# A change to a kernel

A Trainium2 kernel in raw Bass. Each change is traced through the code before it is run; then its result is given, and at the end why.

## The inputs

From the reference program:

~~~python
kernel_name = 'mk_gnn_preln_d4_gnn_r8_22ed6f'
~~~

The reference program's inputs, by name, type and shape:

~~~text
x: float32 [6250, 64]
src: int32 [200000]
dst: int32 [200000]
edge_attr_16: float32 [200000, 16]
edge_attr_8: float32 [200000, 8]
edge_weight: float32 [200000]
L0_gnn_W: float32 [3, 64, 64]
L0_gnn_b: float32 [3, 64]
L1_gnn_W1: float32 [64, 80]
L1_gnn_W2: float32 [64, 64]
L1_gnn_att_l: float32 [64]
L1_gnn_att_r: float32 [64]
L1_gnn_bias: float32 [64]
L1_gnn_ln_gamma: float32 [64]
L1_gnn_ln_beta: float32 [64]
L2_gnn_W1: float32 [136, 64]
L2_gnn_b1: float32 [64]
L2_gnn_W2: float32 [64, 64]
L2_gnn_b2: float32 [64]
L3_gnn_W: float32 [64, 64]
L3_gnn_attn_l: float32 [64]
L3_gnn_attn_r: float32 [64]
L3_gnn_bias: float32 [64]
~~~

## The kernel

This version passes the check below. Parts that the changes do not touch are left out, as marked.

~~~python
import math
from contextlib import ExitStack
import numpy as np
import concourse.bass as bass
from concourse import mybir
F32 = mybir.dt.float32
I32 = mybir.dt.int32
BF16 = mybir.dt.bfloat16
ALU = mybir.AluOpType
ACT = mybir.ActivationFunctionType
AX = mybir.AxisListType
P = 128
N_NODES = 6250
N_EDGES = 200000
D = 64
LAYERS = 3
D16, D8 = 16, 8
T = -(-N_NODES // P)
TP = -(-T // 4) * 4
NB = T + 1
KC = -(-N_EDGES // (P * 32)) * 32
SLAB = 16
GE = 2 * P
BODY = 16
LAG = 8
NG = -(-((N_EDGES + T * (GE - 1)) // GE) // BODY) * BODY
PLACED = [2, 3, 5, 9, 15, 15]
ACT_BINS = 28
PACK = 40
NS = 1680
SCHED = 7
PAY = 32
NO_DST = 8192
W_AT, SRC_AT, DST_AT, E16_AT, E8_AT = 0, 1, 2, 3, 19
ROW = D + 1
ITER = NG // BODY
# ... lines 37 to 45 stand in the diff
BIG = 2.0 ** 100
START = 2.0 ** 90
MAX_NORM = 1.0 - 0.004
ATANH_MAX = math.atanh(MAX_NORM)
LN_EPS = 1e-5
assert STEPS_N % 2 == 1 and 2 * ITER * PIECE == 2 * NG
assert max(PLACED) * 2 * SLAB <= 512 and sum(PLACED) * 2 * SLAB == KC and NS % PACK == 0 and (NS // PACK) % 2 == 0 and KC % (2 * SLAB) == 0
assert NS * P >= NG * GE + P * KC - N_EDGES + GE and P * SCHED >= NG + BODY
C_ID, C_TRI, C_IOTA, C_ONE, C_BIN, C_GRP = 0, P, 2 * P, 3 * P, 4 * P, 4 * P + NB
C_PAD = C_GRP + SCHED
C_MID = C_PAD + PAD_TILES
C_ROW = C_MID + NB
# ... lines 58 to 61 left out
def need(eng, sem, value):
    if isinstance(value, int) and value <= 0:
        return
    eng.wait_ge(sem, value)
class Own:
    def __init__(self, eng, sem):
        self.eng, self.sem, self.n = eng, sem, 0
    def wait(self):
        need(self.eng, self.sem, self.n)
    def count(self, instruction):
        instruction.then_inc(self.sem, 1)
        self.n = self.n + 1
def build(nc, d, out):
    with ExitStack() as ctx:
        def sb(name, shape, dt=F32):
            return ctx.enter_context(nc.sbuf_tensor(name, shape, dt))
        def sem(name):
            return ctx.enter_context(nc.semaphore(name))
# ... lines 80 to 82 left out
        Y = sb("Y", [P, TP, ROW])
        ACC = sb("ACC", [P, TP, ROW])
# ... lines 85 to 90 left out
        SRC = sb("SRC", [P, 2 * NG + 2 * BODY], I32)
# ... lines 92 to 113 left out
        sums = sb("sums", [P, NB])
        before = U[:, :, :].rearrange("p t c -> p (t c)")[:, 0:SCHED * T].rearrange("p (j t) -> p j t", t=T)
        sched_f = sb("sched_f", [P, SCHED])
        sched_i = sb("sched_i", [P, SCHED], I32)
        sched = sb("sched", [1, P * SCHED + LAG], I32)
        const = sb("const", [P, C_ALL])
        ident, tri = const[:, C_ID:C_ID + P], const[:, C_TRI:C_TRI + P]
        iota, ones = const[:, C_IOTA:C_IOTA + P], const[:, C_ONE:C_ONE + P]
        bins, groups = const[:, C_BIN:C_BIN + NB], const[:, C_GRP:C_GRP + SCHED]
        pad_nodes = const[:, C_PAD:C_PAD + PAD_TILES]
        mids = const[:, C_MID:C_MID + NB]
        own_row = const[:, C_ROW:C_ROW + 1]
# ... lines 126 to 129 left out
        W0P = sb("W0P", [P, LAYERS, 2, ROW])
# ... lines 131 to 147 left out
        OHT = sb("OHT", [P, 8, GE], BF16)
        ut = OHT[:, :, :].rearrange("p r e -> p (r e)").bitcast(F32).rearrange("p (b e) -> p b e", b=4)
        idx = sb("idx", [P, 2, BODY], I32)
        G = sb("G", [P, 2 * BODY, ROW])
        OH = sb("OH", [P, 8, 2, P])
        OHB = sb("OHB", [P, 8, 2, P], BF16)
        EL = sb("EL", [P, 8, 2])
        E8S = sb("E8S", [P, 8, P], BF16)
        small_ring = {n: sb("r_" + n, [P, 8]) for n in ("negm", "dm", "corr", "gm", "a1", "a2", "rest")}
        V = sb("V", [P, 4, 2, P])
        negm_lo = sb("negm_lo", [P, 8], BF16)
        RES = sb("RES", [P, LAG + NG + BODY])
        RESw = sb("RESw", [P, BODY + LAG])
# ... lines 161 to 163 left out
        oh_flat = OH[:, :, :, :].rearrange("p q s c -> p (q s c)")
        H = oh_flat[:, 0:4 * 2 * D].rearrange("p (r s c) -> p r s c", s=2, c=D)
        RB = oh_flat[:, 8 * D:8 * D + 4 * 3 * ROW].bitcast(BF16).rearrange("p (r s k c) -> p r s k c", s=2, k=3, c=ROW)
        ZR = sb("ZR", [P, 4, 2, ROW])
        v_flat = V[:, :, :, :].rearrange("p r s c -> p (r s c)")
        gid = v_flat[:, 0:NG]
        E8P = v_flat.bitcast(BF16).rearrange("p (g k c) -> p g k c", k=8, c=2 * D8)
        e8_flat = v_flat.bitcast(BF16).rearrange("p (g c) -> p g c", c=P)
        e8_rest = prod16
        we_f, we_rest = oh_flat[:, 0:P].rearrange("p (h c) -> p h c", h=2), oh_flat[:, P:2 * P]
        we_parts = oh_flat[:, 2 * P:4 * P].bitcast(BF16).rearrange("p (k c) -> p k c", c=P)
# ... lines 175 to 186 stand in the diff
        bank = [ctx.enter_context(nc.psum_tensor(f"bank{i}", [P, 512], F32)) for i in range(8)]
        ps_x = [bank[0], bank[1]]
        ps_m = [bank[2], bank[7]]
        ps_e = [bank[3], bank[4]]
# ... lines 191 to 198 stand in the diff
        sched_d = nc.dram_tensor("sched_d", (P * SCHED,), I32).ap()
        s_const, s_w, s_x, s_dst = sem("s_const"), sem("s_w"), sem("s_x"), sem("s_dst")
        first_rows = sem("first_rows")
        s_gid, win_done = sem("s_gid"), sem("win_done")
        fill_made, filled = sem("fill_made"), sem("filled")
        dve_done = sem("dve_done")
        counted, prefixes = sem("counted"), sem("prefixes")
        bucket_made, signs_summed = sem("bucket_made"), sem("signs_summed")
        sched_made, sched_stored, sched_loaded = sem("sched_made"), sem("sched_stored"), sem("sched_loaded")
        pos_made = sem("pos_made")
        slab_in = [sem("slab_in0"), sem("slab_in1")]
        scattered = [sem("scattered0"), sem("scattered1")]
        pack_in = [sem("pack_in0"), sem("pack_in1")]
        unpacked = sem("unpacked")
        w_small = sem("w_small")
        fn_arg, fn_res = sem("fn_arg"), sem("fn_res")
        mm_src, tr_ready = sem("mm_src"), sem("tr_ready")
        blocks_made = sem("blocks_made")
        ut_ready, y_ready, y_copied = sem("ut_ready"), sem("y_ready"), sem("y_copied")
        table_made, table_stored = sem("table_made"), sem("table_stored")
        idx_ready = [sem("idx_ready0"), sem("idx_ready1")]
        gathered = [[sem(f"gathered{h}_{q}") for q in range(BODY)] for h in range(2)]
        go = sem("go")
        oh_ready, el_ready, x_ready = sem("oh_ready"), sem("el_ready"), sem("x_ready")
        mt_ready, v_ready, of_edge = sem("mt_ready"), sem("v_ready"), sem("of_edge")
        a_done, b_done, e_done, h_done = sem("a_done"), sem("b_done"), sem("e_done"), sem("h_done")
        rest_done, split_done = sem("rest_done"), sem("split_done")
        shift_ready, arg_ready, p_ready = sem("shift_ready"), sem("arg_ready"), sem("p_ready")
        zr_ready, agg_ready, acc_done = sem("zr_ready"), sem("agg_ready"), sem("acc_done")
# ... lines 228 to 234 stand in the diff
        SLOPES = {3: 0.01, 5: 0.2}
        SHARED = {3: 0, 4: NG, 5: 2 * NG}
        WINDOWS = {3: 0, 4: 2 * ITER + 1, 5: 3 * ITER + 1}
        def fetched(n):
            return BODY - ON_CHIP // 2 if PLAN[n][0] == GCN else BODY
        def landed(n):
            return 32 * ITER * (n % LAYERS)
        def upper(word):
            return word.bitcast(BF16)[:, 1:2]
        def steps(eng, body, lag):
            for u in range(BODY):
                body(u, 0)
            with eng.Fori(1, ITER) as i:
                body(None, i)
            for u in range(lag):
                body(u, ITER)
# ... lines 251 to 254 left out
        def _(sp):
# ... lines 256 to 274 left out
            for to, what in small_loads:
                sp.dma_start(to, what).then_inc(s_w, 16)
            sp.dma_start(gid, d["group_ids"]).then_inc(s_gid, 16)
            sp.dma_start(X[:, 0:T, :], d["x"]).then_inc(s_x, 16)
# ... lines 279 to 284 left out
            sp.dma_start(sched[0:1, LAG:LAG + P * SCHED], sched_d.rearrange("(a n) -> a n", a=1)).then_inc(sched_loaded, 16)
# ... lines 286 to 289 left out
            for j in range(len(PLACED)):
                sp.wait_ge(pos_made, j + 1)
                with sp.Fori(max(sum(PLACED[:j]), 1), sum(PLACED[:j + 1])) as i:
# ... lines 293 to 308 left out
            for n in range(PASSES):
# ... lines 310 to 321 left out
                if n == 0:
                    fetch(AHEAD)
                    with sp.Fori(1, ITER - AHEAD) as i:
                        fetch(i + AHEAD)
                        indices(i)
                    with sp.Fori(ITER - AHEAD, ITER) as i:
                        indices(i)
                    continue
                with sp.Fori(1, ITER) as i:
# ... lines 331 to 337 left out
        def _(pool):
            pool.wait_ge(filled, 16 * (NS // PACK))
            with pool.Fori(0, KC // (2 * SLAB)) as i:
# ... lines 341 to 347 left out
            for n, (kind, kb) in enumerate(PLAN):
                used, before_n, each, late = {GCN: (agg_ready, n * NG, 1, 0), ATT: (zr_ready, kb, 1, 0),
                                              MLP: (h_done, kb, 3, 2)}[kind]
                pool.wait_ge(table_stored, 16 * (n + 1))
                def gathers(i):
                    for h in range(2):
                        pool.wait_ge(idx_ready[h], i * 16 + 16 * (n * ITER + 1))
                        for q in range(BODY // 2 * h, min(BODY // 2 * (h + 1), fetched(n))):
                            need(pool, used, i * (BODY * each) + ((before_n + q - BODY + 1) * each - late))
                            pool.sem_inc(go, 1)
                            for c in range(2):
                                j = 2 * q - BODY * h + c
                                pool.indirect_dma_start(
                                    out=G[:, 2 * q + c, :], out_offset=None, in_=table,
# ... lines 362 to 364 left out
                with pool.Fori(1, ITER) as i:
                    gathers(i)
        @block.vector
        def _(v):
# ... lines 369 to 377 left out
            def wide(tile):
                return tile[:, :].unsqueeze(2).to_broadcast([P, TP, D])
            def row_of(r):
                return rows[:, r, :].unsqueeze(1).to_broadcast([P, TP, D])
            A, R = small["arg"], small["res"]
            def reduce64(to, what):
                own.wait()
                own.count(v.tensor_reduce(to, what, AX.X, ALU.add))
            def tt(to, a, b, op):
                own.wait()
                own.count(v.tensor_tensor(to, a, b, op))
            def ts(to, a, s1, s2, op0, op1=ALU.bypass):
                own.wait()
                own.count(v.tensor_scalar(to, a, s1, s2, op0, op1))
            def stt(to, a, s, b, op0, op1):
                own.wait()
                own.count(v.scalar_tensor_tensor(to, a, s, b, op0, op1))
            def recip(to, a):
                own.wait()
                own.count(v.reciprocal(to, a))
            def move(to, a):
                return v.tensor_scalar(to, a, 1.0, None, ALU.mult)
# ... lines 400 to 406 left out
            for k in range(PAD_TILES):
                to = fill[:, k:PACK:PAD_TILES, SRC_AT].bitcast(I32)
                own.count(v.tensor_copy(to, pad_nodes[:, k:k + 1].to_broadcast([P, len(range(k, PACK, PAD_TILES))])))
            own.wait()
            v.memset(fill[:, :, DST_AT:DST_AT + 1].bitcast(I32), NO_DST).then_inc(fill_made, 1)
            own.count(v.memset(X[:, T:TP, :], 0.0))
            own.count(v.memset(sched[:, :], 0))
            own.count(v.memset(SRC[:, 2 * NG:], 0))
            own.count(v.memset(rank, 0.0))
            own.count(v.tensor_copy(iota_b[:, :], iota))
            own.count(v.tensor_copy(ident_b[:, :], ident))
# ... lines 418 to 420 left out
            v.tensor_scalar(bucket, pos_hi, float(T), None, ALU.min).then_inc(bucket_made, 1)
# ... lines 422 to 424 left out
            with v.Fori(0, low) as b:
                own.n = b + at0
                own.wait()
                own.count(v.tensor_scalar(mask, bucket, bins[:, bass.ds(b, 1)], 0.0, ALU.is_equal, ALU.add,
# ... lines 429 to 431 left out
            tt(cnt[:, low:NB], sums[:, low:NB], sums[:, low - 1:NB - 1], ALU.subtract)
# ... lines 433 to 444 left out
            own.count(v.tensor_tensor_scan(cum[:, :], ones[:, 0:NB], grp[:, :], 0.0, ALU.mult, ALU.add))
# ... lines 446 to 448 left out
            tt(before[:, :, :], cum[:, 0:T].unsqueeze(1).to_broadcast([P, SCHED, T]),
               groups.unsqueeze(2).to_broadcast([P, SCHED, T]), ALU.is_le)
            reduce64(sched_f[:, :], before[:, :, :])
            own.wait()
            v.tensor_scalar(sched_i[:, :], sched_f[:, :], float(T - 1), None, ALU.min).then_inc(sched_made, 1)
            v.memset(itmp[:, :, :], 0).then_inc(sched_made, 1)
            c1 = 0
            for units in PLACED:
                c0, c1 = c1, c1 + units * 2 * SLAB
                here = slice(c0, c1)
                ps_mask, ps_scan = bank[3][:, 0:c1 - c0], bank[4][:, 0:c1 - c0]
                at0 = own.n
                with v.Fori(0, NB) as b:
                    own.n = b * 5 + at0
                    one, carry = bins[:, bass.ds(b, 1)], base[:, bass.ds(b, 1)]
                    ts(ps_mask, bucket[:, here], one, None, ALU.is_equal)
                    own.wait()
                    own.count(v.tensor_tensor_scan(ps_scan, ones[:, 0:1].to_broadcast([P, c1 - c0]), ps_mask,
# ... lines 467 to 484 left out
            first = RES[:, LAG:LAG + NG]
            with v.Fori(0, T) as b:
                own.n = b + at0
                stt(first, gid, cum[:, bass.ds(b, 1)], first, ALU.is_equal, ALU.max)
            own.n = at0 + T
            own.wait()
            own.count(v.memset(RES[:, LAG:LAG + 1], 1.0))
# ... lines 492 to 505 left out
            reduce64(we_low[:, 1:2], ident[:, P - 2 * D8:P])
# ... lines 507 to 527 left out
            tt(HB[:, :, :], rows[:, 0:LAYERS, :], h_["norm"][:, :].unsqueeze(2).to_broadcast([P, LAYERS, D]), ALU.mult)
# ... lines 529 to 533 left out
            def norm_to(to, what):
# ... lines 535 to 538 left out
                own.count(v.tensor_copy(to, nodes(R)))
            def standardize(to, what):
                reduce64(nodes(small["a"]), what)
                ts(nodes(small["a"]), nodes(small["a"]), 1.0 / D, None, ALU.mult)
                tt(to, what, wide(small["a"]), ALU.subtract)
                tt(Z[:, :, :], to, to, ALU.mult)
# ... lines 545 to 548 left out
                tt(to, to, wide(small["a"]), ALU.mult)
# ... lines 550 to 565 left out
            def scaled(to, got, at):
                n = to.shape[-1]
                return v.tensor_tensor(to, got, small["a"][:, at].unsqueeze(2).to_broadcast([P, 4, n]), ALU.mult)
# ... lines 569 to 577 left out
            def tiles_of(i, tregs):
                v.load(tregs, sched[0:1, bass.ds(i * BODY, BODY + LAG)] if not isinstance(i, int)
                       else sched[0:1, i * BODY:(i + 1) * BODY + LAG])
                return [v.snap(r, min_val=0, max_val=T - 1) for r in tregs]
            def run_pass(n, tregs):
                kind, kb = PLAN[n]
                gb = n * NG
                att = kind == ATT
# ... lines 586 to 588 left out
                def weighted_one_hot(g, q):
                    need(v, agg_ready, g + (gb - 7))
                    for c in range(2):
                        at = bass.ds(g * 2 + c, 1)
                        o = v.tensor_scalar(OH[:, q, c, :], iota, DL[:, at], W[:, at], ALU.is_equal, ALU.mult)
                    o.then_inc(oh_ready, 1)
                def one_hot(g, u, q):
# ... lines 596 to 600 left out
                    v.tensor_tensor(OHB[:, q, :, :], iota_b[:, :].unsqueeze(1).to_broadcast([P, 2, P]),
                                    DLw[:, 2 * u:2 * u + 2].unsqueeze(2).to_broadcast([P, 2, P]),
                                    ALU.not_equal if att else ALU.is_equal).then_inc(oh_ready, 1)
                def own_scores(g, q, r):
# ... lines 605 to 607 left out
                    v.tensor_tensor(EL[:, r, :], G[:, 2 * q:2 * q + 2, D], EAV[:, bass.ds(g * 2, 2)],
                                    ALU.add).then_inc(el_ready, 1)
                def attributes(g, u, r):
                    need(v, mt_ready, g + (eb - 7))
                    move(E8S[:, r, :], e8_flat[:, u, :]).then_inc(el_ready, 1)
                def choose(i):
                    need(v, code_spread, i + n * (ITER + 1))
                    at = i * (2 * BODY) + (2 * BODY - ON_CHIP)
                    move(chosen[:, :], SRC[:, ds(at, ON_CHIP)]).then_inc(chosen_ready, 1)
                def tile_hots(i, u):
                    j = i * T + n * ITER * T
# ... lines 619 to 624 stand in the diff
                    v.wait_ge(tile_used, i * T + (n * ITER * T + T))
                    need(v, agg_ready, i * BODY + gb)
                    for k in range(ON_CHIP // 2):
                        q = BODY - ON_CHIP // 2 + k
                        got = ps_rows[k][:, 0:6 * D].rearrange("p (s k c) -> p s c k", s=2, k=3)
                        v.tensor_reduce(G[:, 2 * q:2 * q + 2, 0:D], got, AX.X, ALU.add).then_inc(taken[k], 1)
                def need_rows(g, q):
                    v.wait_ge(gathered[n // LAYERS][q], (g - q) * (32 // BODY) + (landed(n) + 32))
                def group_max(g, r, t):
                    m0 = g * 3 + 3 * kb
# ... lines 635 to 645 left out
                def shift(g, r, u):
                    b0 = g * 3 + 3 * kb
                    negm, rest1 = sr["negm"][:, r:r + 1], sr["rest"][:, r:r + 1]
                    last, first = sr["negm"][:, (r - 1) % 8:(r - 1) % 8 + 1], RESw[:, u + LAG:u + LAG + 1]
# ... lines 650 to 663 left out
                def exponents(g, q, r):
                    e0 = g * 2 + 2 * kb
                    el = EL[:, r, :] if n == 3 else G[:, 2 * q:2 * q + 2, D]
# ... lines 667 to 677 left out
                def weigh(g, q, r):
                    v.wait_ge(p_ready, g + (kb + 1))
                    v.tensor_tensor(ZR[:, r % 4, :, 0:D], G[:, 2 * q:2 * q + 2, 0:D],
                                    ZR[:, r % 4, :, D].unsqueeze(2).to_broadcast([P, 2, D]), ALU.mult).then_inc(zr_ready, 1)
                def hidden(g, q, r):
# ... lines 683 to 686 left out
                    v.tensor_tensor(H[:, r, :, :], ps_e[r % 2][:, 0:2 * D].rearrange("p (s c) -> p s c", s=2),
                                    G[:, 2 * q:2 * q + 2, 0:D], ALU.add).then_inc(h_done, 1)
# ... lines 689 to 698 left out
                    v.wait_ge(h_done, g * 3 + (3 * kb + 3))
                    v.tensor_copy(RB[:, r, :, 1, 0:D], H[:, r, :, :]).then_inc(rest_done, 1)
                    yield
                    v.wait_ge(rest_done, g + (kb + 1))
                    v.tensor_tensor(RB[:, r, :, 2, 0:D], H[:, r, :, :], RB[:, r, :, 1, 0:D],
                                    ALU.subtract).then_inc(r_ready, 1)
                    yield
                def add_up(g, r, t):
                    v.wait_ge(agg_ready, g + (gb + 1))
                    need(v, acc_done, g + gb)
# ... lines 709 to 715 stand in the diff
                        return
# ... lines 717 to 723 stand in the diff
                    g = i * BODY + u
                    def go_on(stage):
                        next(stage, None)
                    if kind == MLP:
                        first = hidden(g - 4, (u - 4) % BODY, (u - 4) % 4) if live(4) else iter(())
                        second = rest(g - 5, (u - 5) % 4) if live(5) else iter(())
                        go_on(second)
                        go_on(first)
                        if live(0):
                            one_hot(g, u, u % 8)
                        go_on(second)
                        go_on(first)
                        if live(lag):
                            add_up(g - lag, (u - lag) % 8, t[u - lag + LAG])
                        if live(0):
# ... lines 739 to 741 left out
                    if att:
                        largest = group_max(g - 2, (u - 2) % 8, t[u - 2 + LAG]) if live(2) else iter(())
                        running = shift(g - 3, (u - 3) % 8, u - 3) if live(3) else iter(())
                        edges = exponents(g - 5, (u - 5) % BODY, (u - 5) % 8) if live(5) else iter(())
                        go_on(edges)
                        go_on(running)
                        if live(0):
# ... lines 749 to 752 left out
                        if live(lag):
                            add_up(g - lag, (u - lag) % 8, t[u - lag + LAG])
                        go_on(edges)
                        go_on(running)
                        go_on(largest)
                        if live(6):
                            weigh(g - 6, (u - 6) % BODY, (u - 6) % 8)
                        go_on(largest)
                        if live(0) and n == 3:
                            own_scores(g, u, u % 8)
                        go_on(largest)
                        return
# ... lines 765 to 771 stand in the diff
                    if live(lag):
                        add_up(g - lag, (u - lag) % 8, t[u - lag + LAG])
                def split_attributes(i):
                    need(v, el_ready, i * BODY + eb)
                    raw = EA8[:, bass.ds(i * (2 * BODY), 2 * BODY), :].rearrange("p (g s) c -> p g (s c)", s=2)
                    three = [P, BODY, 3, 2 * D8]
                    first, second, last = E8P[:, :, 0:6:2, :], E8P[:, :, 1:6:2, :], E8P[:, :, 6:8, :]
                    e0 = i * 4 + 1
                    v.tensor_copy(first, raw.unsqueeze(2).to_broadcast(three)).then_inc(split_done, 1)
                    v.wait_ge(split_done, e0)
                    v.tensor_tensor(e8_rest[:, :, :], raw, E8P[:, :, 0, :], ALU.subtract).then_inc(split_done, 1)
                    v.wait_ge(split_done, e0 + 1)
                    v.tensor_copy(second, e8_rest[:, :, :].unsqueeze(2).to_broadcast(three)).then_inc(split_done, 1)
                    v.wait_ge(split_done, e0 + 2)
                    v.tensor_tensor(last, e8_rest[:, :, :].unsqueeze(2).to_broadcast([P, BODY, 2, 2 * D8]),
                                    E8P[:, :, 1, :].unsqueeze(2).to_broadcast([P, BODY, 2, 2 * D8]),
                                    ALU.subtract).then_inc(split_done, 1)
                    v.wait_ge(split_done, e0 + 3)
                def windows(i):
                    if kind == GCN:
                        return
                    last = isinstance(i, int) and i == ITER
                    need(v, oh_ready, i * BODY + gb)
                    if not last:
                        if kind == MLP:
                            split_attributes(i)
                        move(DLw[:, :], DL[:, bass.ds(i * (2 * BODY), 2 * BODY)]).then_inc(win_done, 1)
                    if att:
                        need(v, shift_ready, i * BODY + (kb - 3) if not isinstance(i, int) or i > 0 else kb)
                        move(RESw[:, :], RES[:, bass.ds(i * BODY, BODY + LAG)]).then_inc(win_done, 1)
                    v.wait_ge(win_done, i * (2 if att else 1) + (WINDOWS[n] + (0 if last else 1) + (1 if att else 0)))
                def body(u, i):
                    if u is None:
# ... lines 805 to 813 left out
                if kind == GCN:
                    choose(0)
                clear_sums()
                if n > 0:
                    steps(v, body, lag)
                    v.wait_ge(acc_done, gb + NG)
# ... lines 820 to 824 left out
                with v.Fori(1, ITER - AHEAD) as i:
# ... lines 826 to 828 left out
                own.n = at0 + 16 * (ITER - AHEAD - 1)
                with v.Fori(ITER - AHEAD, ITER) as i:
                    body(None, i)
                for u in range(lag):
                    body(u, ITER)
                v.wait_ge(acc_done, gb + NG)
                v.wait_ge(unpacked, 2 * ITER + 1)
                own.wait()
            def three_parts(parts, what, rest):
                own.wait()
                own.count(v.tensor_copy(parts[0], what))
                tt(rest, what, parts[0], ALU.subtract)
                own.wait()
                own.count(v.tensor_copy(parts[1], rest))
                tt(parts[2], rest, parts[1], ALU.subtract)
            v.wait_ge(sched_loaded, 16)
            v.wait_ge(s_x, 16)
            tregs = [v.alloc_register(f"tile{j}") for j in range(BODY + LAG)]
# ... lines 847 to 851 left out
            def layer_factors(layer, ss):
# ... lines 853 to 857 left out
                ask(v.tensor_tensor(nodes(A), e_, s_, ALU.mult) if layer else v.tensor_copy(nodes(A), e_))
# ... lines 859 to 862 left out
                y2 = hb_small["y2"][:, layer:layer + 1]
# ... lines 864 to 905 left out
            def layer_rows(layer, y):
                hb = HB[:, layer, :].unsqueeze(1).to_broadcast([P, TP, D])
                tt(Z[:, :, :], wide(small["r"]), hb, ALU.mult)
                tt(y, y, wide(small["q"]), ALU.mult)
# ... lines 910 to 921 left out
            def unpack(j):
                for h in range(2):
# ... lines 924 to 931 left out
                    tt(prod16[:, :, :], buf[:, :, E16_AT:E16_AT + D16],
                       ve[:, :].unsqueeze(1).to_broadcast([P, PIECE, D16]), ALU.mult)
# ... lines 934 to 946 left out
            own.count(v.memset(Y[:, :, D:ROW], 0.0))
            for layer in range(LAYERS):
                if layer:
# ... lines 950 to 958 left out
                    layer_factors(layer, args3[:, 2, :])
                    layer_rows(layer, Y[:, :, 0:D]).then_inc(table_made, 1)
# ... lines 961 to 963 left out
                v.wait_ge(table_made, layer + 1)
                three_parts([table_parts[:, :, k, :] for k in range(3)], Y[:, :, 0:D], sums_of)
                run_pass(layer, tregs)
                if layer + 1 < LAYERS:
# ... lines 968 to 970 left out
                if layer + 1 < LAYERS:
# ... lines 972 to 988 left out
            tt(U[:, :, :], U[:, :, :], wide(small["a"]), ALU.mult)
            tt(X[:, :, :], X[:, :, :], U[:, :, :], ALU.add)
            def centre_and_start():
                reduce64(nodes(small["a"]), X[:, :, :])
                ts(nodes(small["a"]), nodes(small["a"]), 1.0 / D, None, ALU.mult)
                tt(U[:, :, :], X[:, :, :], wide(small["a"]), ALU.subtract)
# ... lines 995 to 1000 left out
            def attention(n):
                def take(at, got):
                    own.count(v.tensor_tensor(small["er"][:, at], got[:, :, ROW], small["a"][:, at], ALU.mult))
                    return scaled(Y[:, at, :], got[:, :, 0:ROW], at)
# ... lines 1005 to 1007 left out
                v.memset(Y[:, T:TP, D:ROW], NO_SCORE).then_inc(table_made, 1)
# ... lines 1009 to 1013 left out
                tt(U[:, :, :], ACC[:, :, 0:D], wide(small["c"]), ALU.mult)
# ... lines 1015 to 1028 left out
            own.count(v.memset(RB[:, :, :, 0, D:ROW], 1.0))
# ... lines 1030 to 1034 left out
            tt(Z[:, :, :], ACC[:, :, D:ROW].to_broadcast([P, TP, D]), row_of(B_B2), ALU.mult)
# ... lines 1036 to 1042 left out
        def _(a):
            served = [0]
            A, R = small["arg"], small["res"]
            def serve(func, to, arg, scale=1.0):
                served[0] += 1
                a.wait_ge(fn_arg, served[0])
                a.activation(to, arg, func, scale=scale).then_inc(fn_res, 1)
# ... lines 1050 to 1067 left out
            def rows_evicted(y, squares):
                def evict(at, got):
                    a.activation(y[:, at, 0:D], got[:, :, 0:D], ACT.Copy)
                    a.activation(dot[:, at], got[:, :, D], ACT.Copy)
                    return a.activation(squares[:, at, 0:D], got[:, :, 0:D], ACT.Square)
                return evict
            def node_transposes(m, func):
                for i in range(STEPS_N):
# ... lines 1076 to 1078 left out
                    if func == ACT.Relu and i == 2:
                        nodes_fn(ACT.Sqrt)
            def transposed_one_hot(g, r, eb, used, ub, scale, bias):
                a.wait_ge(mt_ready, g + (eb + 1))
                need(a, used, g + (ub - 7))
                return a.activation(OHT[:, r, :], ps_m[r % 2][:, 0:GE], ACT.Identity, scale=scale, bias=bias)
            def att_pass(n):
                kb, eb = PLAN[n][1], SHARED[n]
                sr = small_ring
                def weights(g, r):
                    a.wait_ge(arg_ready, g + (kb + 1))
                    a.wait_ge(shift_ready, g + (kb + 1))
                    need(a, agg_ready, g + (n * NG - 3))
                    need(a, acc_done, g + (n * NG - 7))
                    a.activation(ZR[:, r % 4, :, D], arg_[:, r, :], ACT.Exp)
                    a.activation(sr["corr"][:, r:r + 1], sr["dm"][:, r:r + 1], ACT.Exp, scale=-1.0).then_inc(p_ready, 1)
                def matrices(g, q16, q, r):
                    a.wait_ge(oh_ready, g + (n * NG + 1))
                    need(a, agg_ready, g + (n * NG - 7))
                    a.activation(OH[:, q, :, :], OHB[:, q, :, :], ACT.Identity, scale=-1.0, bias=ones[:, 0:1])
# ... lines 1099 to 1103 left out
                    for c in range(2):
                        o = a.activation(V[:, r % 4, c, :], OHB[:, q, c, :], ACT.Identity, scale=-BIG,
                                         bias=EL[:, r, c:c + 1] if n == 3 else G[:, 2 * q16 + c, D:ROW])
                    o.then_inc(v_ready, 1)
                    transposed_one_hot(g, r, eb, of_edge, kb, -1.0, ones[:, 0:1]).then_inc(oht_ready, 1)
                def body(u, i):
                    for u in range(BODY) if u is None else [u]:
                        if not isinstance(i, int) or 0 <= BODY * i + u - 1 < NG:
                            matrices(i * BODY + (u - 1), (u - 1) % BODY, (u - 1) % 8, (u - 1) % 8)
                        if not isinstance(i, int) or 0 <= BODY * i + u - 5 < NG:
                            weights(i * BODY + (u - 5), (u - 5) % 8)
                steps(a, body, 5)
            def mlp_pass(n):
                kb, eb = PLAN[n][1], SHARED[n]
                def transposed(g, r):
                    transposed_one_hot(g, r, eb, pre_ready, kb, 1.0, 0.0)
                    need(a, pre_ready, g + (kb - 3))
                    a.activation(E8T[:, r % 4, :], ps_m[r % 2][:, GE:GE + P], ACT.Copy).then_inc(oht_ready, 1)
                def body(u, i):
                    for u in range(BODY) if u is None else [u]:
# ... lines 1124 to 1137 stand in the diff
                b = NB - ACT_BINS - 1 + j
                need(a, signs_summed, j - 1)
                a.activation(signs[:, j % 2, :], bucket, ACT.Sign, scale=-1.0, bias=mids[:, b:b + 1],
                             accum_out=sums[:, b:b + 1]).then_inc(signs_summed, 1)
            serve(ACT.Sqrt, hb_small["r"][:, :], hb_small["arg"][:, :])
            serve(ACT.Tanh, hb_small["t"][:, :], hb_small["norm"][:, :])
            nodes_fn(ACT.Sqrt)
            nodes_fn(ACT.Sqrt)
            for layer in range(LAYERS):
                if layer:
                    node_product(layer, ROW, rows_evicted(Y, U), {}, ACT.Relu)
                    serve(ACT.Sqrt, res3[:, :, :], args3[:, :, :])
                else:
                    node_product(0, ROW, rows_evicted(ACC, Z), {})
                    nodes_fn(ACT.Sqrt)
# ... lines 1153 to 1159 stand in the diff
            att_pass(3)
            nodes_fn(ACT.Sqrt)
            node_transposes(4, ACT.Relu)
            mlp_pass(4)
            node_transposes(5, ACT.Copy)
            node_transposes(6, ACT.Relu)
            att_pass(5)
        @block.tensor
        def _(pe):
            pe.wait_ge(s_const, 16)
            pe.wait_ge(counted, 1)
            pe.matmul(ps_x[0][:, 0:NB], tri, cnt[:, :], start=True, stop=True)
            pe.matmul(ps_x[0][:, NB:2 * NB], ones, cnt[:, :], start=True, stop=True).then_inc(prefixes, 1)
            pe.wait_ge(s_w, 16 * N_SMALL)
            pe.matmul(ps_x[1][:, 0:1], W1_1s[:, :, :].rearrange("p h c -> p (h c)"), att_l[:, :], start=True, stop=True)
            pe.matmul(ps_x[1][:, 8:8 + D16], att_l[:, :].to_broadcast([D, P]), W1_1[:, D:D + D16], start=True, stop=True)
            pe.matmul(ps_x[1][:, 32:34], W3T[:, :, :].rearrange("p h c -> p (h c)"), att3[:, :], start=True,
                      stop=True).then_inc(w_small, 1)
            def node_product(m, weight, n, source=U):
                def transposed(i, b):
                    need(pe, ut_ready, STEPS_N * m + i - 1)
                    for k in range(2):
                        pair = source[:, 4 * i + 2 * k:4 * i + 2 * k + 2, :].rearrange("p t c -> p (t c)")
                        o = pe.matmul(ps_tt[b][:, k * P:(k + 1) * P], pair, ident, start=True, stop=True)
                    o.then_inc(tr_ready, 1)
                def products(i, b):
                    pe.wait_ge(ut_ready, STEPS_N * m + i + 1)
                    need(pe, y_copied, STEPS_N * m + i - 1)
                    for k in range(2):
                        o = pe.matmul(ps_ty[b][:, 2 * k * n:2 * (k + 1) * n], ut[:, b, k * P:(k + 1) * P], weight,
                                      start=True, stop=True)
                    o.then_inc(y_ready, 1)
                pe.wait_ge(mm_src, m + 1)
                transposed(0, 0)
                for i in range(STEPS_N):
# ... lines 1195 to 1204 stand in the diff
            def gcn_pass(n):
                def spread(i):
# ... lines 1207 to 1213 stand in the diff
                    if u == 0:
# ... lines 1215 to 1221 stand in the diff
                                          table_parts[:, tile, :, :].rearrange("p k c -> p (k c)"),
                                          start=tile == 0 and c % 2 == 0, stop=tile == T - 1 and c % 2 == 1)
                        o.then_inc(tile_used, 1)
                spread(0)
                def body(u, i):
# ... lines 1227 to 1240 stand in the diff
                        else sched[0:1, i * BODY:(i + 1) * BODY + LAG])
                return [pe.snap(r, min_val=0, max_val=T - 1) for r in tregs]
            def with_tiles(step):
                def body(u, i):
                    if u is None:
                        t = tiles_of(i)
                        for u in range(BODY):
                            step(u, i, t)
                    else:
                        if u == 0:
# ... lines 1251 to 1253 left out
            def transposes(g, q, r, n):
                pe.wait_ge(oh_ready, g + (n * NG + 1))
                need(pe, oht_ready, g + (SHARED[n] - 1))
                for c in range(2):
                    o = pe.matmul(ps_m[r % 2][:, c * P:(c + 1) * P], OHB[:, q, c, :], ident_b[:, :], start=True, stop=True)
                return o
            def att_pass(n):
                kb, eb = PLAN[n][1], SHARED[n]
                def matrix(g, r):
                    pe.wait_ge(v_ready, g + (kb + 1))
                    need(pe, a_done, g * 3 + (3 * kb - 5))
                    for c in range(2):
                        o = pe.transpose(ps_x[r % 2][:, c * P:(c + 1) * P], V[:, r % 4, c, :], ident)
                    o.then_inc(x_ready, 1)
                def to_edges(g, r, t):
# ... lines 1269 to 1272 left out
                    for c in range(2):
                        one = OHT[:, r, c * P:(c + 1) * P]
# ... lines 1275 to 1280 left out
                    o.then_inc(of_edge, 1)
                def step(u, i, t):
                    def live(back):
                        return not isinstance(i, int) or 0 <= BODY * i + u - back < NG
                    g = i * BODY + u
                    if live(4):
                        to_edges(g - 4, (u - 4) % 8, t[u - 4 + LAG])
                    if live(2):
                        matrix(g - 2, (u - 2) % 8)
                    if live(1):
                        transposes(g - 1, (u - 1) % 8, (u - 1) % 8, n).then_inc(mt_ready, 1)
# ... lines 1292 to 1298 stand in the diff
                def attributes(g, r):
                    pe.wait_ge(el_ready, g + (eb + 1))
                    pe.matmul(ps_m[r % 2][:, GE:GE + P], E8S[:, r, :], ident_b[:, :], start=True, stop=True).then_inc(mt_ready, 1)
                def products(g, r, t):
                    pe.wait_ge(oht_ready, g + (eb + 1))
                    need(pe, h_done, g * 3 + (3 * kb - 5))
                    pe.matmul(ps_e[r % 2][:, 0:2 * D], E8T[:, r % 4, :], WE[:, :], start=True, stop=False)
                    for c in range(2):
                        for k in range(3):
                            o = pe.matmul(ps_e[r % 2][:, c * D:(c + 1) * D], OHT[:, r, c * P:(c + 1) * P],
                                          Z3[k][:, bass.ds(t, 1), :].rearrange("p a c -> p (a c)"),
                                          start=False, stop=c == 1 and k == 2)
                    o.then_inc(pre_ready, 1)
                def part_sums(g, q, r):
                    pe.wait_ge(r_ready, g + (kb + 1))
                    need(pe, acc_done, g + (n * NG - 1))
                    for c in range(2):
                        for k in range(3):
                            w = ROW if k == 0 else D
                            o = pe.matmul(ps_a[r % 2][:, 0:w], OHB[:, q, c, :], RB[:, r % 4, c, k, 0:w],
                                          start=c == 0 and k == 0, stop=c == 1 and k == 2)
                    o.then_inc(agg_ready, 1)
                def step(u, i, t):
                    def live(back):
                        return not isinstance(i, int) or 0 <= BODY * i + u - back < NG
                    g = i * BODY + u
                    if live(3):
                        products(g - 3, (u - 3) % 8, t[u - 3 + LAG])
                    if live(1):
                        transposes(g - 1, (u - 1) % 8, (u - 1) % 8, n)
                        attributes(g - 1, (u - 1) % 8)
                    if live(6):
# ... lines 1331 to 1333 left out
            tregs = [pe.alloc_register(f"tile{j}") for j in range(BODY + LAG)]
# ... lines 1335 to 1337 left out
            for layer in range(LAYERS):
                node_product(layer, pair_of(W0P[:, layer, :, :]), ROW, sums_of if layer else U)
                gcn_pass(layer)
# ... lines 1341 to 1347 left out
def constants():
    c = np.zeros((P, C_ALL), np.float32)
    c[:, C_ID:C_ID + P] = np.eye(P)
    c[:, C_TRI:C_TRI + P] = np.triu(np.ones((P, P)), 1)
# ... lines 1352 to 1355 left out
    c[:, C_PAD:C_PAD + PAD_TILES] = np.arange(T * P, TP * P).reshape(PAD_TILES, P).T
# ... lines 1357 to 1359 left out
def kernel(x, src, dst, edge_attr_16, edge_attr_8, edge_weight, L0_gnn_W, L0_gnn_b, L1_gnn_W1, L1_gnn_W2,
# ... lines 1361 to 1364 left out
    (x, src, dst, ea16, ea8, ew, w0, b0, w1_1, w1_2, al, ar, bias, gamma, beta, w2_1, b1, w2_2, b2, w3, al3, ar3,
# ... lines 1366 to 1371 left out
    payload[N_EDGES:, SRC_AT] = T * P + np.arange(P * KC - N_EDGES) % (PAD_TILES * P)
# ... lines 1373 to 1377 left out
    xp = np.zeros((T * P, D), np.float32)
    xp[:N_NODES] = x
    stacked = np.concatenate([b0, np.stack([bias, gamma, beta, b1, b2, bias3])])
    arrays = {
        "constants": constants(),
        "group_ids": np.broadcast_to(np.arange(NG, dtype=np.float32), (P, NG)),
        "payload": payload.view(np.float32).reshape(P, KC, PAY),
        "dst": payload[:, DST_AT].reshape(P, KC),
        "x": xp.reshape(T, P, D).transpose(1, 0, 2),
        "rows_b": np.broadcast_to(stacked, (P, N_ROWS, D)),
        "w0t": w0.transpose(2, 0, 1),
        "w1_1": w1_1, "att_l": al[:, None], "att_r": ar[:, None], "w1_2t": w1_2.T,
        "w2_1": w2_1, "w2_2": w2_2,
        "w3": w3, "w3t": w3.T, "att3": np.stack([al3, ar3], 1),
# ... lines 1392 to 1394 left out
    d = {k: nc.dram_tensor("in_" + k, v.shape, mybir.dt.from_np(v.dtype), kind="ExternalInput").ap() for k, v in arrays.items()}
    out = nc.dram_tensor("out", (N_NODES, D), F32, kind="ExternalOutput").ap()
# ... lines 1397 to 1399 left out
~~~

## The check

Each version is built for the chip and then run in the instruction-level simulator with its race detector on. The run must end, and the outputs must be finite and agree with the reference within bounds. A version can fail by a data race, a semaphore race, a deadlock, NaN or inf, wrong values, a read of memory that it has not written, or a refusal by the build. The simulator fills memory that was never written with NaN and refuses most reads of bytes that still belong to an earlier tile.

## Change 1, to the kernel above

~~~diff
--- before.py
+++ after.py
@@ -37,9 +37,11 @@
 PASSES = 6
 PIECE = BODY
 AHEAD = 3
-ON_CHIP = 4
-SLOTS = 8
+ON_CHIP = 6
+SLOTS = 7
 TILES_A_STEP = 4
+GCN_LAG = 3
+SHARE = 3
 STEPS_N = TP // 4
 PAD_TILES = TP - T
 NO_SCORE = -2.0 ** 60
@@ -175,12 +177,17 @@
         we_low = oh_flat[:, 4 * P:4 * P + 2]
         E8T = sb("E8T", [P, 4, P], BF16)
         chosen = sb("chosen", [P, ON_CHIP])
-        code = OHB[:, :, :, :].rearrange("p q s c -> p (q s c)")[:, 0:ON_CHIP * P]
-        tile_rows = [t_.bitcast(BF16) if t_ is v_flat else t_ for t_ in
-                     (OHT[:, :, :].rearrange("p r e -> p (r e)"), v_flat)]
+        code = E8S[:, :, :].rearrange("p q c -> p (q c)")[:, 0:ON_CHIP * P]
+        slot_homes = [(OHT[:, :, :].rearrange("p r e -> p (r e)"), 0), (OHT[:, :, :].rearrange("p r e -> p (r e)"), P * BODY // 2),
+                      (v_flat.bitcast(BF16), 0), (v_flat.bitcast(BF16), P * BODY // 2),
+                      (OHB[:, :, :, :].rearrange("p q s c -> p (q s c)"), 0),
+                      (OHB[:, :, :, :].rearrange("p q s c -> p (q s c)"), P * BODY // 2),
+                      (ZR[:, :, :, :].rearrange("p r s c -> p (r s c)").bitcast(BF16), 0)]
+        by_scalar = [t for t in range(T) if SHARE and t % SHARE == SHARE - 1]
+        by_vector = [t for t in range(T) if t not in by_scalar]
         def tile_hot(t):
-            at = t % SLOTS // 2 * (ON_CHIP * P)
-            return tile_rows[t % 2][:, at:at + ON_CHIP * P]
+            home, at = slot_homes[t % SLOTS]
+            return home[:, at:at + ON_CHIP * P]
         u_parts = U[:, :, :].rearrange("p t c -> p (t c)").bitcast(BF16).rearrange("p (k t c) -> p k t c", k=2, c=D)
         Z3 = [u_parts[:, 0, :, :], u_parts[:, 1, :, :],
               EAV[:, 0:TP * D // 2].bitcast(BF16).rearrange("p (t c) -> p t c", c=D)]
@@ -191,8 +198,9 @@
         ps_a = [bank[5], bank[6]]
         ps_tt = [bank[5], bank[0]]
         ps_ty = [bank[6], bank[1]]
-        ps_code = bank[4]
-        ps_rows = [bank[2], bank[3], bank[7], bank[0]]
+        ps_code = [bank[4], bank[0]]
+        ps_rows = [bank[2], bank[3], bank[7]]
+        ps_sums = [bank[5 + r % 2][:, r // 2 * 4 * D:r // 2 * 4 * D + D] for r in range(4)]
         packed = nc.dram_tensor("packed", (P, NS, PAY), F32).ap()
         packed_rows = packed.rearrange("p s c -> (p s) c")
         table = nc.dram_tensor("table", (P * TP, ROW), F32).ap()
@@ -228,7 +236,8 @@
         oht_ready, pre_ready, r_ready = sem("oht_ready"), sem("pre_ready"), sem("r_ready")
         out_made, out_stored = sem("out_made"), sem("out_stored")
         chosen_ready, code_spread, code_ready = sem("chosen_ready"), sem("code_spread"), sem("code_ready")
-        tile_ready, tile_used = sem("tile_ready"), sem("tile_used")
+        tile_ready, tile_made, tile_used = sem("tile_ready"), sem("tile_made"), sem("tile_used")
+        squared = sem("squared")
         taken = [sem(f"taken{k}") for k in range(ON_CHIP // 2)]
         GCN, ATT, MLP = "gcn", "att", "mlp"
         PLAN = [(GCN, 0), (GCN, NG), (GCN, 2 * NG), (ATT, 0), (MLP, 0), (ATT, NG)]
@@ -619,6 +628,8 @@
                     if u == 0:
                         v.wait_ge(code_ready, i + (n * (ITER + 1) + 1))
                     for tile in range(u * TILES_A_STEP, min((u + 1) * TILES_A_STEP, T)):
+                        if tile in by_scalar:
+                            continue
                         need(v, tile_used, j + max(tile - SLOTS + 1, 0))
                         v.tensor_scalar(tile_hot(tile), code, float(tile), None, ALU.is_equal).then_inc(tile_ready, 1)
                 def take_rows(i):
@@ -709,7 +720,7 @@
                     acc = ACC[:, bass.ds(t, 1), :].rearrange("p a c -> p (a c)")
                     if kind == GCN:
                         acc = sums_of[:, bass.ds(t, 1), :].rearrange("p a c -> p (a c)")
-                        v.tensor_tensor(acc, acc, ps_a[r % 2][:, 0:D], ALU.add).then_inc(acc_done, 1)
+                        v.tensor_tensor(acc, acc, ps_sums[r % 4], ALU.add).then_inc(acc_done, 1)
                         return
                     if kind == MLP:
                         v.tensor_tensor(acc, acc, ps_a[r % 2][:, 0:ROW], ALU.add).then_inc(acc_done, 1)
@@ -717,7 +728,7 @@
                     v.wait_ge(p_ready, g + (kb + 1))
                     v.scalar_tensor_tensor(acc, acc, sr["corr"][:, r:r + 1], ps_a[r % 2][:, 0:ROW],
                                            ALU.mult, ALU.add).then_inc(acc_done, 1)
-                lag = {GCN: 1, ATT: 8, MLP: 7}[kind]
+                lag = {GCN: GCN_LAG, ATT: 8, MLP: 7}[kind]
                 def step(u, i, t):
                     def live(back):
                         return not isinstance(i, int) or 0 <= BODY * i + u - back < NG
@@ -765,7 +776,7 @@
                     if live(0):
                         tile_hots(i, u)
                         weighted_one_hot(g, u % 8)
-                    if live(0) and u == 10:
+                    if live(0) and u == 3:
                         choose(i + 1)
                     if live(0) and u == 13:
                         take_rows(i)
@@ -1124,14 +1135,30 @@
                         if not isinstance(i, int) or 0 <= BODY * i + u - 1 < NG:
                             transposed(i * BODY + (u - 1), (u - 1) % 8)
                 steps(a, body, 1)
-            def codes(n):
-                def made(i):
+            def gcn_pass(n):
+                n_v, n_a = len(by_vector), len(by_scalar)
+                def codes(i):
                     a.wait_ge(code_spread, i + (n * (ITER + 1) + 1))
-                    need(a, tile_ready, i * T + n * ITER * T)
-                    a.activation(code, ps_code[:, 0:ON_CHIP * P], ACT.Identity, bias=own_row).then_inc(code_ready, 1)
-                made(0)
-                with a.Fori(1, ITER + 1) as i:
-                    made(i)
+                    need(a, tile_ready, i * n_v + n * ITER * n_v)
+                    need(a, tile_made, i * n_a + n * ITER * n_a)
+                    for h in range(0, ON_CHIP, 4):
+                        wide = min(ON_CHIP - h, 4) * P
+                        o = a.activation(code[:, h * P:h * P + wide], ps_code[h // 4][:, 0:wide], ACT.Identity, bias=own_row)
+                    o.then_inc(code_ready, 1)
+                def tiles(i):
+                    if n_a:
+                        a.wait_ge(code_ready, i + (n * (ITER + 1) + 1))
+                    for k, tile in enumerate(by_scalar):
+                        need(a, tile_used, i * T + (n * ITER * T + max(tile - SLOTS + 1, 0)))
+                        a.activation(tile_hot(tile), code, ACT.Square, scale=-1.0, bias=bins[:, tile:tile + 1]).then_inc(squared, 1)
+                        a.wait_ge(squared, i * n_a + (n * ITER * n_a + k + 1))
+                        a.activation(tile_hot(tile), tile_hot(tile), ACT.Relu, scale=-1.0, bias=ones[:, 0:1]).then_inc(tile_made, 1)
+                codes(0)
+                tiles(0)
+                codes(1)
+                with a.Fori(1, ITER) as i:
+                    tiles(i)
+                    codes(i + 1)
             a.wait_ge(s_const, 16)
             a.wait_ge(bucket_made, 1)
             for j in range(ACT_BINS + 1):
@@ -1153,7 +1180,7 @@
                 nodes_fn(ACT.Tanh)
                 nodes_fn(ACT.Sqrt)
                 nodes_fn(ACT.Ln)
-                codes(layer)
+                gcn_pass(layer)
             serve(ACT.Sqrt, res3[:, 0:2, :], args3[:, 0:2, :])
             nodes_fn(ACT.Tanh)
             node_transposes(3, ACT.Relu)
@@ -1195,10 +1222,10 @@
                     if i + 1 < STEPS_N:
                         transposed(i + 1, (i + 1) % 2)
                     products(i, i % 2)
-            def sums(g, q, r, n, parts, w):
-                need(pe, acc_done, g + (n * NG - 1))
+            def sums(g, q, to, behind, n, parts):
+                need(pe, acc_done, g + (n * NG + 1 - behind))
                 for c in range(2):
-                    o = pe.matmul(ps_a[r % 2][:, 0:w], OH[:, q, c, :], parts[c], start=c == 0, stop=c == 1)
+                    o = pe.matmul(to, OH[:, q, c, :], parts[c], start=c == 0, stop=c == 1)
                 o.then_inc(agg_ready, 1)
             def need_rows(g, q, n):
                 pe.wait_ge(gathered[n // LAYERS][q], (g - q) * (32 // BODY) + (landed(n) + 32))
@@ -1207,7 +1234,7 @@
                     pe.wait_ge(chosen_ready, i + (n * (ITER + 1) + 1))
                     need(pe, code_ready, i + n * (ITER + 1))
                     for c in range(ON_CHIP):
-                        o = pe.matmul(ps_code[:, c * P:(c + 1) * P], chosen[:, c:c + 1].to_broadcast([P, P]), ident,
+                        o = pe.matmul(ps_code[c // 4][:, c % 4 * P:(c % 4 + 1) * P], chosen[:, c:c + 1].to_broadcast([P, P]), ident,
                                       start=True, stop=True)
                     o.then_inc(code_spread, 1)
                 def rows_from_table(i, u):
@@ -1215,7 +1242,10 @@
                         for k in range(ON_CHIP // 2):
                             need(pe, taken[k], i + n * ITER)
                     for tile in range(u * TILES_A_STEP, min((u + 1) * TILES_A_STEP, T)):
-                        pe.wait_ge(tile_ready, i * T + (n * ITER * T + tile + 1))
+                        if tile in by_scalar:
+                            pe.wait_ge(tile_made, i * len(by_scalar) + (n * ITER * len(by_scalar) + by_scalar.index(tile) + 1))
+                        else:
+                            pe.wait_ge(tile_ready, i * len(by_vector) + (n * ITER * len(by_vector) + by_vector.index(tile) + 1))
                         for c in range(ON_CHIP):
                             o = pe.matmul(ps_rows[c // 2][:, c % 2 * 3 * D:(c % 2 + 1) * 3 * D],
                                           tile_hot(tile)[:, c * P:(c + 1) * P],
@@ -1227,14 +1257,14 @@
                     for u in range(BODY) if u is None else [u]:
                         g = i * BODY + u
                         rows_from_table(i, u)
-                        if u == 13:
+                        if u == 6:
                             spread(i + 1)
                         pe.wait_ge(oh_ready, g + (n * NG + 1))
                         if u < fetched(n):
                             need_rows(g, u, n)
                         else:
                             pe.wait_ge(taken[u - fetched(n)], i + (n * ITER + 1))
-                        sums(g, u % 8, u % 2, n, [G[:, 2 * u + c, 0:D] for c in range(2)], D)
+                        sums(g, u % 8, ps_sums[u % 4], 4, n, [G[:, 2 * u + c, 0:D] for c in range(2)])
                 steps(pe, body, 0)
             def tiles_of(i):
                 pe.load(tregs, sched[0:1, bass.ds(i * BODY, BODY + LAG)] if not isinstance(i, int)
@@ -1292,7 +1322,7 @@
                     if live(7):
                         r = (u - 7) % 4
                         pe.wait_ge(zr_ready, g + (kb - 6))
-                        sums(g - 7, (u - 7) % 8, r, n, [ZR[:, r, c, :] for c in range(2)], ROW)
+                        sums(g - 7, (u - 7) % 8, ps_a[r % 2][:, 0:ROW], 2, n, [ZR[:, r, c, :] for c in range(2)])
                 steps(pe, with_tiles(step), 7)
             def mlp_pass(n):
                 kb, eb = PLAN[n][1], SHARED[n]
~~~

### Trace

1. Hunks in order.
   - Constants: `ON_CHIP = 6`, `SLOTS = 7`, new `GCN_LAG = 3` and `SHARE = 3`.
   - Buffers: `code` moves from `OHB` to `E8S`. Seven `slot_homes` lie in `OHT`, `v_flat`, `OHB` and `ZR`. `by_scalar` and `by_vector` split the tiles.
   - PSUM: `ps_code` becomes banks 4 and 0, `ps_rows` banks 2, 3 and 7, and `ps_sums` is four places in banks 5 and 6.
   - Semaphores: `tile_made` and `squared` are new.
   - Vector: `tile_hots` skips scalar tiles, `add_up` reads `ps_sums[r % 4]`, the lag goes from 1 to 3, and `choose` moves from u=10 to u=3.
   - Scalar: `gcn_pass` with `codes` and `tiles` replaces `codes`.
   - Tensor: `sums` takes a target and `behind`, `spread` moves from u=13 to u=6, and the tile waits are split by maker.

2. Sizes. N_NODES 6250 gives T=49 and TP=52, and NG=832 gives ITER=52. `fetched` is 16-3=13 for GCN. Scalar tiles are 2, 5, ..., 47 (16 of them), leaving 33 vector tiles. A slot is 6*128=768 bf16. OHT, V as bf16 and OHB each hold 2048, so offsets 0 and 1024 fit. ZR is 4*2*65=520 fp32, or 1040 bf16. E8S holds 1024. The only visible SBUF growth is 8 bytes in `chosen`.

3. Is the scalar one-hot right? `bins[:, tile]` holds the bin number, since the same columns feed the `is_equal` test on `bucket`; its constant fill is left out. Square gives (tile-code)^2 and Relu(1-x) gives 1 at equality and 0 for any integer difference. Integers below 256 are exact in bf16, and larger ones round to values that are at least 256, above tile 48. The in-place second activation waits for `squared` at `i*n_a + n*ITER*n_a + k + 1`, which is the exact count. The values hold.

4. Slot reuse. Tile 8 reuses slot 1 of tile 1: the scalar waits for `tile_used` at least 8-7+1=2, so tile 1 has been read. Tile 7 on vector waits for 1, so tile 0 has been read. At i=1, tile 0 waits for 49, so all of body 0 has been read. First use of `v_flat` by scalar (tile 2) follows the chain `chosen_ready`, `code_spread`, `code_ready`, which starts at vector's `choose(0)`, after the setup reads of `gid`. No overwrite appears here. Aliases of the left-out buffers cannot be examined.

5. Does `code` get overwritten early? `codes(1)` waits for `tile_ready` 33 and `tile_made` 16, so every tile of body 0 is built. `choose(1)` needs `code_spread` 1, which `spread(0)` gives. `spread(1)` at u=6 needs `chosen_ready` 2 and `code_ready` 1. Each pass has 53 `choose`, 53 `spread` and 53 `codes` (1+1+51), matching `ITER + 1`. At i=52 `choose` reads SRC columns 1690 to 1695, inside 1696.

6. Deadlock? Vector at u=13 waits for `tile_used` of all 49 tiles. The tensor engine reaches tile 48 at u=12, after sums of u=11, which need `acc_done` 8: group 7, added in vector step 10. Up to tile 48 no `acc_done` wait of the tensor engine asks for more. `sums(13)` then waits for `taken[0]`, which vector issues in step 13. `tiles(0)` finishes before `codes(1)`, and the tensor engine does not need `codes(1)` within body 0. The pipeline advances.

7. PSUM outside the sums. `spread` writes banks 4 and 0 in 512 and 256 columns; scalar reads both after `code_spread`, and the next spread waits for `code_ready`, which the last of the two in-order activations raises. Banks 2, 3 and 7 are written again only after `taken[k]`. Bank 0 is no longer a row bank, and 192*2=384 columns fit one bank. These stay ordered.

8. Now `ps_sums = [bank[5 + r % 2][:, r // 2 * 4 * D:r // 2 * 4 * D + D] for r in range(4)]`. Group 0 is bank 5 columns 0-63, group 1 bank 6 columns 0-63, group 2 bank 5 columns 256-319, group 3 bank 6 columns 256-319. Column ranges are disjoint, but groups g and g-2 share a bank and all quadrants. Could the tensor engine write group g while vector reads group g-2?

9. The tensor side waits `need(pe, acc_done, g + (n * NG + 1 - behind))` with behind=4, so `acc_done` is at least g-3: groups up to g-4 added. It also waits for `oh_ready` g+1, raised in vector step g before that step's `add_up(g-3)`. On in-order vector that implies only add_up(g-4). Vector adds g-2 in step g+1, after `v.wait_ge(agg_ready, g + (gb + 1))`, which for g-2 asks for g-1 sums: sums through g-2, not g.

10. With numbers, pass 0: `sums(2)` into bank 5 has no `acc_done` wait (2-3 is negative) and needs `oh_ready` 3. Vector step 3 does `add_up(0)`, reading bank 5, after `agg_ready` 1. Nothing makes `add_up(0)` wait for `agg_ready` 3, nor `sums(2)` for `acc_done` 1. At u=3, tile_hots wait at most for tile 15-6=9 (tile 15 is on vector), used in tensor step u=2 before `sums(2)`. That puts vector near the very moment `sums(2)` runs. A middle trip, g=30: `sums(30)` in bank 5 against `add_up(28)` in step 31 (u=15), where no tiles remain to order them.

11. Could another wait close it? `weighted_one_hot(g+1)` needs `agg_ready` at g+1-7=g-6, far too loose. `take_rows` orders only at body boundaries. The previous form, `acc_done` at g-1 with two whole banks, made g-2 added before g was written; `behind = 4` removes precisely that order. The Trainium skill's PSUM page says collisions go by bank and quadrant, not address: a TensorE write and a VectorE read of disjoint columns in one bank still raise an error and spoil the read.

12. Does the bit clearing matter separately? `start` of group 2 clears the bank's written bits, but group 0 is complete and its data remain, as that page states. The attention call keeps `ps_a[r % 2]` with behind=2, the old distance, so the fault is confined to GCN.

13. Weighing. Slots, codes, counts and progress close. The sole fault found is unordered tensor writes and vector reads in banks 5 and 6, present from group 2 onward in every GCN pass. Whether the checker compares by bank or bytes decides the outcome; since bank conflicts count as data races here, a conflict report is expected first.

Verdict before the run: it fails with a data race (chance of passing: 27 in 100).

### Result

The version failed with a data race.

~~~text
PsumBankConflict: PSUM bank conflict (core 0): DVE READ(bank5) and the earlier PE WRITE(bank5) both use PSUM bank 5, partitions 0-31, and nothing orders them: the earlier instruction is PE instruction #141 and engine DVE is only synchronized with PE instructions through #121.
Prior Instruction I-15953 :  PE Matmult out=[dt.float32@bank5_set+256:[[512, 128], [1, 64]]] in=[dt.float32@G_set+325:[[2080, 128], [1, 64]], dt.float32@OH_set+640:[[2048, 128], [1, 128]]] start_tensor_calc=False stop_tensor_calc=True tile_size=(128, 128) tile_position=(0, 0)  update:S[agg_ready]++1
Current Instruction I-3270 : DVE TensorTensor out=[dt.float32@ACC_set:R[DVE_tmp_3275][[3380, 128], [1, 64]]] in=[dt.float32@ACC_set:R[DVE_tmp_3275][[3380, 128], [1, 64]], dt.float32@bank5_set:[[512, 128], [1, 64]]] op=AluOpType.add  update:S[acc_done]++1
~~~

## Trying a fix

Steps 8 to 11 found it: `sums(2)` writes bank5+256 while `add_up(0)` reads bank5 at offset 0. GCN's `behind` must be 2. The same slip: pass-end `codes(ITER)` reads bank 0, and no printed wait orders the next `transposed(1, 1)` behind it; a final `code_ready` wait supplies that.

~~~diff
--- before.py
+++ after.py
@@ -1265,6 +1265,7 @@
                         else:
                             pe.wait_ge(taken[u - fetched(n)], i + (n * ITER + 1))
-                        sums(g, u % 8, ps_sums[u % 4], 4, n, [G[:, 2 * u + c, 0:D] for c in range(2)])
+                        sums(g, u % 8, ps_sums[u % 4], 2, n, [G[:, 2 * u + c, 0:D] for c in range(2)])
                 steps(pe, body, 0)
+                pe.wait_ge(code_ready, (n + 1) * (ITER + 1))
             def tiles_of(i):
                 pe.load(tregs, sched[0:1, bass.ds(i * BODY, BODY + LAG)] if not isinstance(i, int)
~~~

`sums(g)` now waits until group g-2 is added. Vector does that in step g+1, whose waits need nothing after `sums(g)`: at u=13 `take_rows` needs tile 48, read before `sums(12)`. The end wait asks for 53 codes a pass, exactly what scalar makes without further tensor work. No deadlock follows. The remaining risk is an alias or count in left-out lines, which the first fault could have hidden; a pass is likelier. Chance of passing: 77 in 100.

The patched version passed the check.

The run confirms that the two edits together pass; the patched version was not run on a chip. The distance of 2 cures the bank sharing and keeps `GCN_LAG`, `ON_CHIP` and the scalar tiles. It gives up the slack of four places: `sums(g)` now waits for vector's step g+1. The closing `code_ready` wait was not tested alone, and its need rests on left-out lines around `mm_src`. Changing the `ps_sums` table alone would not do under the wait of 4: each of the four places would need a bank of its own, and a GCN pass already uses banks 0, 2, 3, 4 and 7 besides 5 and 6, which leaves only bank 1.

## Why change 1 failed

The deciding rule is that bank and quadrant count, not address. It stands in the message and in the Trainium skill's PSUM page. Before the change, two whole banks and a wait for `acc_done` g-1 kept every write behind the read of the bank's last group. By that page a chip is harmed when the accesses overlap: `PSUM_COLLISION` and wrong data read.

The trace in hindsight. The trace's verdict was right. Steps 9 and 10 decided it and named the reported pair, `sums(2)` against `add_up(0)`.

Step 10, "wait at most for tile 15-6=9": 9 is the count, so the last tile covered is 8; the message's #121 fits that tile. Step 11, "`take_rows` orders only at body boundaries": it also waits for `tile_used` of all 49 tiles at u=13, which places vector after `sums` of u=11. That does not cover `sums(12)`, so the race stands.

The result settles step 13's doubt whether the checker goes by bank or bytes: by bank. Step 4 left hidden aliases open, and the passing run shows no fault there. Step 7 did not test bank 0 against `node_product`, so its "These stay ordered" claims more than it shows: the printed lines do not order the last `codes(ITER)` of pass 0 or 1 before the next `transposed(1, 1)`. The patched version adds a wait for that, but no run shows whether the fault exists without it.

To carry over. When a change packs more accumulation places into the same PSUM banks and loosens the reuse wait to match, recount the wait per bank and quadrant: the writer and the reader of the last group in that bank and quadrant must be ordered one after the other, even where the columns are disjoint.
